# A change to a kernel

A Trainium2 kernel in Tile for eight cores. Each change is traced through the code before it is run; then its result is given, and at the end why.

## The inputs

From the reference program:

~~~python
kernel_name = 'mk_macaron_d1_jaxref_r4_0c7779'
~~~

The reference program's inputs, by name, type and shape, before any split over the cores:

~~~text
L0_attn_x: bfloat16 [4, 1024, 256]
L0_attn_W_dq: bfloat16 [256, 64]
L0_attn_W_uq: bfloat16 [64, 256]
L0_attn_W_dkv: bfloat16 [256, 64]
L0_attn_W_uk: bfloat16 [64, 256]
L0_attn_W_uv: bfloat16 [64, 256]
L0_attn_W_o: bfloat16 [256, 256]
L0_ffn_gate_weight: bfloat16 [8, 256]
L0_ffn_gate_up_proj: bfloat16 [8, 512, 256]
L0_ffn_down_proj: bfloat16 [8, 256, 256]
L0_ffn_similarity_matrix: bfloat16 [8, 8]
~~~

## The kernel

This version passes the check below. Lines that stand in the diff are not repeated here, as marked.

~~~python
from collections import deque
import numpy as np
import concourse.bass as bass
from concourse import mybir
F16 = mybir.dt.float16
BF = mybir.dt.bfloat16
F32 = mybir.dt.float32
U32 = mybir.dt.uint32
ALU = mybir.AluOpType
ACT = mybir.ActivationFunctionType
AX = mybir.AxisListType
GROUPS = [list(range(8))]
BIG = 60000.0
def input_shard_spec():
    return {"L0_attn_x": (("core_a", "core_b"), None, None)}
class K:
    pass
def load_consts(k):
    nc, cp = k.nc, k.cp
    pid = nc.partition_id()
    k.par = pid % 2
    k.bat = pid // 2
    x = k.ins["L0_attn_x"]
    k.x = cp.tile([128, 4, 256], BF, name="x")
    xv = x[0].rearrange("(t a p q) d -> p a q t d", t=4, a=2, p=2, q=64)
    nc.sync.dma_start(out=k.x[0:64], in_=xv[bass.ds(k.par, 1), 0].squeeze(0))
    nc.scalar.dma_start(out=k.x[64:128], in_=xv[bass.ds(k.par, 1), 1].squeeze(0))
    cst = np.zeros((128, 521), np.float16)
    cst[:, 0:128] = np.eye(128)
    cst[:, 256:264] = np.arange(8)
    cst[16::32, 264] = 1.0
    for s in range(2):
        for r in range(32):
            cst[r::32, 265 + 128 * s + 32 * s + r : 265 + 128 * s + 128 : 64] = 1.0
    cc = cp.tile([128, 521], F16, name="cst")
    nc.sync.dma_start(out=cc[:], in_=nc.inline_tensor(cst, name="c_cst")[:, :])
    k.id16 = cc[:, 0:128]
    k.sel = cc[:, 265:521].rearrange("p (s n) -> p s n", s=2)
    k.idb = cp.tile([128, 128], BF, name="idb")
    nc.vector.tensor_copy(k.idb[:], k.id16)
    k.mhalf = cp.tile([128, 4], F32, name="mhalf")
    nc.vector.memset(k.mhalf[:], -0.5)
    warm = cp.tile([128, 4], F32, name="warm")
    nc.scalar.activation(warm[:], k.mhalf[:], ACT.Silu)
    k.negmx = cp.tile([128, 2, 8, 128], F16, name="negmx")
    nc.vector.memset(k.negmx[:], 0.0)
    k.Vaug = cp.tile([128, 8, 16, 17], F16, name="Vaug")
    nc.vector.memset(k.Vaug[:, :, :, 16:17], 1.0)
    k.P = []
    for T in range(4):
        p = cp.tile([128, 4, 1024], F16, name=f"P{T}")
        nc.vector.memset(p[:, :, 0:64], 0.0)
        k.P.append(p)
    k.Wuk = cp.tile([64, 16, 32], BF, name="Wukp")
# ... lines 55 to 75 stand in the diff
    k.wgT = cp.tile([128, 8, 2, 512], BF, name="wgT")
    k.wdT = cp.tile([128, 8, 2, 256], BF, name="wdT")
    k.cc = cc
    k.id32 = cp.tile([8, 8], F32, name="id32")
    nc.vector.tensor_copy(k.id32[:], k.id16[0:8, 0:8])
    k.iota8 = cp.tile([128, 8], F32, name="iota8")
    nc.vector.tensor_copy(k.iota8[:], cc[:, 256:264])
    k.kbias = cp.tile([128, 1], F32, name="kbias")
    nc.vector.tensor_copy(k.kbias[:], cc[:, 264:265])
# ... lines 85 to 95 stand in the diff
    m = np.zeros((2, 128, 768), np.float16)
    q, kk = np.arange(64)[:, None], np.arange(128)[None, :]
    for p in range(2):
        one = np.where(kk > 64 * p + q, -BIG, 0.0).astype(np.float16)
        m[p, :, 384:512] = np.tile(one, (2, 1))
        for s in range(2):
            m[p, :, 512 + 128 * s : 640 + 128 * s] = np.tile(one[32 * s : 32 * s + 32], (4, 1))
    k.mask = cp.tile([128, 768], F16, name="mask")
    mt = nc.inline_tensor(m, name="c_mask")
    nc.sync.dma_start(out=k.mask[:], in_=mt[bass.ds(k.par, 1), :, :].squeeze(0))
# ... lines 106 to 121 stand in the diff
    )
def transpose_expert(k, e):
    nc = k.nc
    pg = k.mm.tile([128, 2, 512], BF, tag="mm", name="pg")
    for hk in range(2):
        for t in range(4):
            nc.tensor.transpose(pg[:, hk, 128 * t : 128 * t + 128], k.wg[e][:, t, 128 * hk : 128 * hk + 128], k.idb[:])
    if e % 3 == 2:
        nc.vector.tensor_copy(k.wgT[:, e], pg[:])
    else:
        nc.scalar.copy(k.wgT[:, e], pg[:])
def transpose_down(k, e):
    nc = k.nc
    pd = k.mm.tile([128, 2, 2, 256], BF, tag="mm", name="pd")
    for i in range(2):
        for fk in range(2):
            for t in range(2):
                nc.tensor.transpose(
                    pd[:, i, fk, 128 * t : 128 * t + 128], k.wdn[e + i][:, t, 128 * fk : 128 * fk + 128], k.idb[:]
# ... lines 141 to 229 stand in the diff
    nc.tensor.matmul(pc[:], lhsT=k.ones[:], rhs=oh[:], start=True, stop=True)
    cnt = wp.tile([16, 8], F32, name=name + "cnt")
    nc.vector.tensor_reduce(cnt[:], pc.rearrange("p t e -> p e t"), axis=AX.X, op=ALU.add)
    allc = wp.tile([16, 8, 8], F32, name=name + "allc")
    with k.tc.collective(replica_groups=GROUPS, shared_outs=[allc[:]], sems=1) as cc:
        inc = cc.remote_dma_broadcast_einops(allc[:], cnt[:], remote_sem=cc.sems[0], repeat="R p f -> S p R f")
        cc.wait_inc(cc.sems[0], inc, acquire=[allc[:]])
# ... lines 237 to 275 stand in the diff
    for s, off in ((0, 0), (1, 256)):
        for fh in range(2):
            for hk in range(2):
                nc.tensor.matmul(
                    p[s][:, 256 * fh : 256 * fh + 256],
                    lhsT=k.wgT[:, e, hk, off + 128 * fh : off + 128 * fh + 128],
                    rhs=xT[:, hk, :],
                    start=hk == 0,
                    stop=hk == 1,
                )
    ho = hu[:, e].rearrange("p a b -> p (a b)")
    if silu:
        sg = wp.tile([128, 512], F32, name="th", bufs=3)
# ... lines 289 to 298 stand in the diff
    wb = wp.tile([128, 8, 256], F16, name="wb", bufs=2)
    for q in range(4):
# ... lines 301 to 328 stand in the diff
    for hk in range(2):
        nc.tensor.matmul(pc[:], lhsT=k.Wd[:, hk], rhs=ln.hi[:, hk, :], start=hk == 0, stop=hk == 1)
    nc.vector.tensor_copy(cT[:, c], pc[:])
def exchange_c(k, cT, c, crecv):
    with k.tc.collective(replica_groups=GROUPS, shared_outs=[crecv[:]], sems=1) as cc:
        inc = cc.remote_dma_broadcast_einops(
            crecv[:], cT[0:64, c], remote_sem=cc.sems[0], repeat="R p f -> S p R f"
        )
        cc.wait_inc(cc.sems[0], inc, acquire=[crecv[:]])
def build_kv(k, crecv, c):
    nc, wp = k.nc, k.wp
    kvx = wp.tile([64, 4, 2, 64], F16, name="kvx", bufs=2)
    rv = crecv.rearrange("p (b r) f -> p b r f", r=2)[:, bass.ds(k.bat, 1)].squeeze(1)
    nc.gpsimd.tensor_copy(
        kvx.rearrange("p j r t -> p r j t"), rv.rearrange("p r (j t) -> p r j t", t=64)
    )
    kf = kvx.rearrange("p j r t -> p (j r t)")
    for T in range(4):
        pk = k.mm.tile([128, 512], F32, tag="mm", name="pk")
        nc.tensor.matmul(
            pk[:], lhsT=k.Wuk[:, 4 * T : 4 * T + 4].rearrange("p h d -> p (h d)"), rhs=kf[:], start=True, stop=True
        )
        nc.scalar.activation(k.KT[:, T, 512 * c : 512 * c + 512], pk[:], ACT.Identity, bias=k.kbias[:])
    for q in range(2):
        pv = k.mm.tile([128, 2, 256], F32, tag="mm", name="pv")
        for i in range(2):
            o = 256 * q + 128 * i
            nc.tensor.matmul(pv[:, i], lhsT=kf[:, o : o + 128], rhs=k.wuv[:], start=True, stop=True)
        i = 4 * c + 2 * q
        nc.vector.tensor_copy(k.Vaug[:, i : i + 2, :, 0:16], pv.rearrange("p i (h d) -> p i h d", d=16))
def queries(k, cT, J, Ts, negate, name):
    nc = k.nc
    c, o, n = J // 2, 128 * (J % 2), len(Ts)
    pq = k.sm.tile([128, n, 128], F32, tag="sm", name="pq")
    for x, T in enumerate(Ts):
        nc.tensor.matmul(
            pq[:, x],
            lhsT=k.Wuq[64:128, 4 * T : 4 * T + 4].rearrange("p h d -> p (h d)"),
            rhs=cT[64:128, c, o : o + 128],
            start=x == 0,
            stop=x == n - 1 and not negate,
            skip_group_check=True,
        )
    if negate:
        for x, T in enumerate(Ts):
            for jj in range(2):
                nc.tensor.matmul(
                    pq[:, x, 64 * jj : 64 * jj + 64],
                    lhsT=k.negmx[:, T // 2, 2 * J + jj, :],
                    rhs=k.id16[:, 64 * (T % 2) : 64 * (T % 2) + 64],
                    start=False,
                    stop=x == n - 1 and jj == 1,
                    skip_group_check=True,
                )
    Q = k.wp.tile([128, n, 128], F16, name=name, bufs=2)
    nc.scalar.copy(Q[:], pq[:])
    return Q
def row_max(k, Q1, J, Tp):
    nc, wp = k.nc, k.wp
    for jj in range(2):
        j = 2 * J + jj
        n = (j + 1) * 128
        chunks = [(s, min(512, n - s)) for s in range(0, n, 512)]
        mt = wp.tile([128, 4], F32, name="mt", bufs=2)
        for s, w in chunks:
            for gp in range(2):
                ps = [k.mm.tile([128, 512], F32, tag="mm", name="p1") for _ in range(2)]
                for i in range(2):
                    g = 2 * gp + i
                    for th in range(2):
                        T = 2 * Tp + th
                        nc.tensor.matmul(
                            ps[i][64 * th : 64 * th + 64, 0:w],
                            lhsT=Q1[32 * g : 32 * g + 32, T, 64 * jj : 64 * jj + 64],
                            rhs=k.KT[32 * g : 32 * g + 32, T, s : s + w],
                            start=True,
                            stop=True,
                            skip_group_check=True,
# ... lines 407 to 426 stand in the diff
    segs = [(2 * J + 1, 64, 64)] + [(i, 0, 128) for i in range(2 * J, -1, -1)]
    dst = 64
    for si, ss in enumerate([segs[0:4], segs[4:8]]):
        if not ss:
            continue
        w = sum(s[2] for s in ss)
        for gp in range(2):
            ps = [k.mm.tile([128, 512], F32, tag="mm", name="p2") for _ in range(2)]
            col = 0
            for i, q0, n in ss:
                for y in range(2):
                    g = 2 * gp + y
                    nc.tensor.matmul(
                        ps[y][:, col : col + n],
                        lhsT=k.KT[32 * g : 32 * g + 32, T, 128 * i : 128 * i + 128],
                        rhs=Q2[32 * g : 32 * g + 32, x, q0 : q0 + n],
                        start=col == 0,
                        stop=True,
                        skip_group_check=True,
                    )
                col += n
            if si == 0:
                for hf in range(2):
                    for y in range(2):
                        r = slice(64 * gp + 32 * y, 64 * gp + 32 * y + 32)
                        nc.tensor.matmul(
                            ps[y][:, 0:128],
                            lhsT=k.maskr[r, hf],
                            rhs=k.sel[r, hf],
                            start=False,
                            stop=True,
                            skip_group_check=True,
                        )
            for y in range(2):
                nc.scalar.activation(k.P[T][:, 2 * gp + y, dst : dst + w], ps[y][:, 0:w], ACT.Exp)
            yield
        dst += w
def attn_out(k, J):
    nc, wp = k.nc, k.wp
    av = k.sm.tile([128, 16, 17], F32, tag="sm", name="av")
    for T in range(4):
        for g in range(4):
            h = 4 * T + g
            for b in range(2 * J + 2):
                i = 2 * J + 1 - b
                nc.tensor.matmul(
                    av[:, h],
                    lhsT=k.P[T][:, g, 128 * b : 128 * b + 128],
                    rhs=k.Vaug[:, i, h],
                    start=(h == 0 and b == 0),
                    stop=b == 2 * J + 1,
                    skip_group_check=True,
                )
        if T % 2:
            yield
    rc = wp.tile([128, 16, 1], F32, name="rc", bufs=2)
    nc.vector.reciprocal(rc[:], av[:, :, 16:17])
    at = wp.tile([128, 16, 16], F16, name="at", bufs=2)
    nc.vector.tensor_tensor(at[:], av[:, :, 0:16], rc.to_broadcast([128, 16, 16]), ALU.mult)
    af = at.rearrange("p h d -> p (h d)")
    yield
    pt = k.sm.tile([128, 2, 128], F16, tag="sm", name="atp")
    for kt in range(2):
        nc.tensor.transpose(pt[:, kt], af[:, 128 * kt : 128 * kt + 128], k.id16)
    aT = wp.tile([128, 2, 128], F16, name="aT", bufs=2)
    nc.vector.tensor_copy(aT[:], pt[:])
    yield
    po = k.sm.tile([128, 256], F32, tag="sm", name="po")
    for kt in range(2):
        nc.tensor.matmul(po[:], lhsT=aT[:, kt], rhs=k.wo[:, kt], start=kt == 0, stop=kt == 1)
# ... lines 497 to 503 stand in the diff
        while aux:
            try:
                next(aux[0])
                return
            except StopIteration:
                aux.popleft()
    def maxima(J, Tp):
        if Tp == 0 and J not in Q1:
            Q1[J] = queries(k, cT, J, range(4), False, "Q1")
        yield from row_max(k, Q1[J], J, Tp)
    def exps(J, Tp):
        Q2 = queries(k, cT, J, (2 * Tp, 2 * Tp + 1), True, "Q2")
        for x in range(2):
            yield from scores_exp(k, Q2, J, 2 * Tp + x, x)
    for t in range(len(stages) + 2):
        units = []
        if t < len(stages):
            J, Tp = stages[t]
            n = 8 if J >= 2 else 4
            g = maxima(J, Tp)
            units += [((i + 0.5) / n, g) for i in range(n)]
        if 0 < t <= len(stages):
            J, Tp = stages[t - 1]
            n = 8 if J >= 2 else 4
            g = exps(J, Tp)
            units += [(0.3 + 0.7 * (i + 0.5) / n, g) for i in range(n)]
        if t > 1 and stages[t - 2][1] == 1:
            aux.append(attn_out(k, stages[t - 2][0]))
        aux.extend(extra.get(t, ()))
        for _, g in sorted(units, key=lambda u: u[0]):
            next(g)
# ... lines 535 to 552 stand in the diff
    k.tc, k.nc, k.ins, k.outs = tc, nc, ins, outs
    PS = bass.MemoryType.PSUM
    with (
        tc.tile_pool(name="cp", bufs=1) as cp,
        tc.tile_pool(name="wp", bufs=1) as wp,
        tc.tile_pool(name="mmp", bufs=6, space=PS) as mm,
        tc.tile_pool(name="smp", bufs=2, space=PS) as sm,
    ):
        k.cp, k.wp, k.mm, k.sm = cp, wp, mm, sm
        load_consts(k)
        k.x1 = cp.tile([128, 4, 256], F32, name="x1")
        k.x2 = cp.tile([128, 4, 256], F32, name="x2")
# ... lines 565 to 645 stand in the diff
~~~

## The check

Each version is built for the chip and then run in the instruction-level simulator with its race detector on. The run must end, and the outputs must be finite and agree with the reference within bounds. A version can fail by a data race, a semaphore race, a deadlock, NaN or inf, wrong values, a read of memory that it has not written, or a refusal by the build. The simulator fills memory that was never written with NaN and refuses most reads of bytes that still belong to an earlier tile. Tile gives a tile its slot at its first write; tiles of one tag take their slots in the order in which the code first writes them, while other ready work may be reordered; a deadlock over slots is found when the kernel is built.

## Change 1, to the kernel above

~~~diff
--- before.py
+++ after.py
@@ -55,21 +55,20 @@
     k.Wuq = cp.tile([128, 16, 32], BF, name="Wuqp")
     nc.vector.memset(k.Wuk[:], 0.0)
     nc.vector.memset(k.Wuq[:], 0.0)
+    k.zero = cp.tile([128, 512], F16, name="zero")
+    nc.vector.memset(k.zero[:], 0.0)
     g, d = k.ins["L0_ffn_gate_up_proj"], k.ins["L0_ffn_down_proj"]
     gw = cp.tile([8, 256], BF, name="gw")
+    nc.scalar.dma_start(out=gw[:], in_=k.ins["L0_ffn_gate_weight"][:, :])
     k.wg, k.wdn = [], []
-    for e in range(8):
-        eng = nc.sync if e % 2 == 0 else nc.scalar
-        wn = k.wp.tile([128, 4, 256], BF, name="wng", bufs=8)
-        eng.dma_start(out=wn[:], in_=g[e].rearrange("(t p) h -> p t h", p=128))
-        k.wg.append(wn)
-        if e == 0:
-            nc.scalar.dma_start(out=gw[:], in_=k.ins["L0_ffn_gate_weight"][:, :])
-    for e in range(8):
-        eng = nc.sync if e % 2 == 0 else nc.scalar
-        wn = k.wp.tile([128, 2, 256], BF, name="wnd", bufs=8)
-        eng.dma_start(out=wn[:], in_=d[e].rearrange("(t p) f -> p t f", p=128))
-        k.wdn.append(wn)
+    for e in range(0, 8, 2):
+        wn = k.wp.tile([128, 2, 4, 256], BF, name="wng", bufs=4)
+        nc.sync.dma_start(out=wn[:], in_=g[e : e + 2].rearrange("e (t p) h -> p e t h", p=128))
+        k.wg += [wn[:, 0], wn[:, 1]]
+    for e in range(0, 8, 4):
+        wn = k.wp.tile([128, 4, 2, 256], BF, name="wnd", bufs=2)
+        nc.sync.dma_start(out=wn[:], in_=d[e : e + 4].rearrange("e (t p) f -> p e t f", p=128))
+        k.wdn += [wn[:, i] for i in range(4)]
     k.sim = cp.tile([8, 8], BF, name="sim")
     nc.sync.dma_start(out=k.sim[:], in_=k.ins["L0_ffn_similarity_matrix"][:, :])
     k.gw = gw
@@ -85,11 +84,20 @@
     k.ones = cp.tile([128, 16], F16, name="ones")
     nc.vector.memset(k.ones[:], 1.0)
 def gate_T(k):
-    nc = k.nc
-    k.gT = k.cp.tile([128, 2, 8], BF, name="gT")
-    gp = k.sm.tile([128, 2, 8], BF, tag="sm", name="gp")
-    for hk in range(2):
-        nc.tensor.transpose(gp[:, hk], k.gw[:, 128 * hk : 128 * hk + 128], k.idb[0:8, 0:8])
+    nc, cp = k.nc, k.cp
+    mean = cp.tile([8, 1], F32, name="gmean")
+    nc.vector.tensor_reduce(mean[:], k.gw[:], axis=AX.X, op=ALU.add)
+    nc.vector.tensor_scalar(mean[:], mean[:], 1.0 / 256, None, ALU.mult)
+    gc = cp.tile([8, 256], F32, name="gc")
+    nc.vector.tensor_scalar(gc[:], k.gw[:], mean[:], None, ALU.subtract)
+    gh = cp.tile([8, 2, 256], F16, name="gh")
+    nc.vector.tensor_copy(gh[:, 0], gc[:])
+    nc.vector.tensor_tensor(gh[:, 1], gc[:], gh[:, 0], ALU.subtract)
+    k.gT = cp.tile([128, 2, 2, 8], F16, name="gT")
+    gp = k.sm.tile([128, 2, 2, 8], F16, tag="sm", name="gp")
+    for i in range(2):
+        for hk in range(2):
+            nc.tensor.transpose(gp[:, i, hk], gh[:, i, 128 * hk : 128 * hk + 128], k.id16[0:8, 0:8])
     nc.vector.tensor_copy(k.gT[:], gp[:])
 def attn_consts(k):
     nc, cp = k.nc, k.cp
@@ -106,16 +114,16 @@
     k.mrow = k.mask[:, 0:512]
     k.maskr = k.mask[:, 512:768].rearrange("p (s n) -> p s n", s=2)
     k.Wd = cp.tile([128, 2, 128], BF, name="Wdc")
-    nc.sync.dma_start(out=k.Wd[:, :, 0:64], in_=k.ins["L0_attn_W_dkv"].rearrange("(t p) c -> p t c", p=128))
-    nc.scalar.dma_start(out=k.Wd[:, :, 64:128], in_=k.ins["L0_attn_W_dq"].rearrange("(t p) c -> p t c", p=128))
+    nc.gpsimd.dma_start(out=k.Wd[:, :, 0:64], in_=k.ins["L0_attn_W_dkv"].rearrange("(t p) c -> p t c", p=128))
+    nc.gpsimd.dma_start(out=k.Wd[:, :, 64:128], in_=k.ins["L0_attn_W_dq"].rearrange("(t p) c -> p t c", p=128))
     wuk = cp.tile([64, 256], BF, name="wuk")
     wuq = cp.tile([128, 256], BF, name="wuq")
     k.wuv = cp.tile([64, 256], BF, name="wuv")
     nc.sync.dma_start(out=wuk[:], in_=k.ins["L0_attn_W_uk"][:, :])
-    nc.scalar.dma_start(out=wuq[64:128, :], in_=k.ins["L0_attn_W_uq"][:, :])
+    nc.sync.dma_start(out=wuq[64:128, :], in_=k.ins["L0_attn_W_uq"][:, :])
     nc.sync.dma_start(out=k.wuv[:], in_=k.ins["L0_attn_W_uv"][:, :])
     k.wo = cp.tile([128, 2, 256], BF, name="wo")
-    nc.scalar.dma_start(out=k.wo[:], in_=k.ins["L0_attn_W_o"].rearrange("(t p) c -> p t c", p=128))
+    nc.sync.dma_start(out=k.wo[:], in_=k.ins["L0_attn_W_o"].rearrange("(t p) c -> p t c", p=128))
     nc.gpsimd.tensor_copy(k.Wuk[:, :, 0:16], wuk.rearrange("p (h d) -> p h d", d=16))
     nc.gpsimd.tensor_scalar(
         k.Wuq[64:128, :, 0:16], wuq[64:128, :].rearrange("p (h d) -> p h d", d=16), 0.25, 1.0, ALU.mult, ALU.mult
@@ -141,89 +149,116 @@
                 )
     nc.vector.tensor_copy(k.wdT[:, e : e + 2], pd[:])
 class LN:
-    def __init__(self, k, src, c):
+    def __init__(self, k, src, ts):
         nc, wp = k.nc, k.wp
-        self.k, self.src, self.c = k, src, c
-        mv = self.mv = wp.tile([128, 2, 2], F32, name="mv", bufs=2)
-        for t in range(2):
+        self.k = k
+        mv = wp.tile([128, 2, 2], F32, name="mv", bufs=2)
+        for i, t in enumerate(ts):
             st = wp.tile([128, 6], F32, name="st", bufs=2)
-            nc.vector.bn_stats(st[:], src[:, 2 * c + t])
-            nc.vector.bn_aggr(mv[:, t], st[:])
+            nc.vector.bn_stats(st[:], src[:, t])
+            nc.vector.bn_aggr(mv[:, i], st[:])
         rs = self.rs = wp.tile([128, 2], F32, name="rs", bufs=2)
         ve = wp.tile([128, 2], F32, name="ve", bufs=2)
         nc.vector.tensor_scalar(ve[:], mv[:, :, 1], 1e-5, None, ALU.add)
         nc.gpsimd.tensor_tensor(rs[:], ve[:], k.mhalf[:, 0:2], ALU.pow)
         self.xh = wp.tile([128, 2, 256], F16, name="xh", bufs=2)
-        for t in range(2):
+        for i, t in enumerate(ts):
             nc.vector.tensor_scalar(
-                self.xh[:, t], src[:, 2 * c + t], mv[:, t, 0:1], rs[:, t : t + 1], ALU.subtract, ALU.mult
+                self.xh[:, i], src[:, t], mv[:, i, 0:1], rs[:, i : i + 1], ALU.subtract, ALU.mult
             )
     def high(self):
-        self.hi = self._transposed(self.xh, "hT")
+        self.hi = transposed(self.k, self.xh, F16, "hT")
         return self
-    def _transposed(self, xh, name):
-        k, nc = self.k, self.k.nc
-        pt = k.sm.tile([128, 2, 256], F16, tag="sm", name="lnpt")
-        xT = k.wp.tile([128, 2, 256], F16, name=name, bufs=2)
-        for hk in range(2):
-            for t in range(2):
-                nc.tensor.transpose(pt[:, hk, 128 * t : 128 * t + 128], xh[:, t, 128 * hk : 128 * hk + 128], k.id16)
-        nc.vector.tensor_copy(xT[:], pt[:])
-        return xT
-    def residue(self):
+def transposed(k, xh, dt, name, bufs=2):
+    nc = k.nc
+    pt = k.sm.tile([128, 2, 256], dt, tag="sm", name="lnpt")
+    xT = k.wp.tile([128, 2, 256], dt, name=name, bufs=bufs)
+    for hk in range(2):
+        for t in range(2):
+            nc.tensor.transpose(
+                pt[:, hk, 128 * t : 128 * t + 128],
+                xh[:, t, 128 * hk : 128 * hk + 128],
+                k.id16 if dt == F16 else k.idb[:],
+            )
+    nc.vector.tensor_copy(xT[:], pt[:])
+    return xT
+class Route:
+    def __init__(self, k, src, ts, c, W, oh):
+        self.k, self.src, self.ts, self.c, self.W, self.oh = k, src, ts, c, W, oh
+    def split(self):
         k, nc, wp = self.k, self.k.nc, self.k.wp
-        self.xl = wp.tile([128, 2, 256], F16, name="xl", bufs=1)
+        if self.src.dtype == BF:
+            return
+        t0, t1 = self.ts
+        assert t1 > t0
+        pair = self.src[:, t0 : t1 + 1 : t1 - t0]
+        self.hl = wp.tile([128, 2, 2, 256], F16, name="hl", bufs=1)
+        nc.gpsimd.tensor_copy(self.hl[:, 0], pair)
+        nc.gpsimd.tensor_tensor(self.hl[:, 1], pair, self.hl[:, 0], ALU.subtract)
+    def turn(self):
+        k = self.k
+        if self.src.dtype == BF:
+            t0, t1 = self.ts
+            self.xT = [transposed(k, self.src[:, t0 : t1 + 1 : t1 - t0], BF, "rT")]
+        else:
+            self.xT = [transposed(k, self.hl[:, i], F16, "rT") for i in range(2)]
+    def choose(self):
+        k, nc, wp, c, oh = self.k, self.k.nc, self.k.wp, self.c, self.oh
+        lg = k.sm.tile([128, 2, 8], F32, tag="sm", name="lg")
+        terms = [(x, i) for x in self.xT for i in range(2)]
         for t in range(2):
-            xf = wp.tile([128, 256], F32, name="xf", bufs=2)
-            nc.vector.tensor_scalar(
-                xf[:], self.src[:, 2 * self.c + t], self.mv[:, t, 0:1], self.rs[:, t : t + 1], ALU.subtract, ALU.mult
-            )
-            nc.vector.tensor_tensor(self.xl[:, t], xf[:], self.xh[:, t], ALU.subtract)
-    def low(self):
-        self.lo = self._transposed(self.xl, "lT")
-def route(k, ln, c, W, oh):
-    nc, wp = k.nc, k.wp
-    lg = k.sm.tile([128, 2, 8], F32, tag="sm", name="lg")
-    for t in range(2):
-        n = 0
-        for xT in (ln.hi, ln.lo):
-            for hk in range(2):
-                nc.tensor.matmul(
-                    lg[:, t], lhsT=xT[:, hk, 128 * t : 128 * t + 128], rhs=k.gT[:, hk], start=n == 0, stop=n == 3
-                )
-                n += 1
-    ls = wp.tile([128, 2, 8], F32, name="ls", bufs=2)
-    nc.vector.tensor_copy(ls[:], lg[:])
-    mx = wp.tile([128, 2, 8], F32, name="mx8", bufs=2)
-    ix = wp.tile([128, 2, 8], U32, name="ix8", bufs=2)
-    for t in range(2):
-        nc.vector.max(mx[:, t], ls[:, t])
-    for t in range(2):
-        nc.vector.max_index(ix[:, t], mx[:, t], ls[:, t])
-    w12 = wp.tile([128, 2, 2], F32, name="w12", bufs=2)
-    df = wp.tile([128, 2], F32, name="df", bufs=2)
-    nc.vector.tensor_tensor(df[:], mx[:, :, 1], mx[:, :, 0], ALU.subtract)
-    th = wp.tile([128, 2], F32, name="rth", bufs=2)
-    nc.scalar.activation(th[:], df[:], ACT.Tanh, scale=0.5)
-    ixf = wp.tile([128, 2, 2], F32, name="ixf", bufs=2)
-    nc.vector.tensor_copy(ixf[:], ix[:, :, 0:2])
-    io = k.iota8.unsqueeze(1).to_broadcast([128, 2, 8])
-    nc.vector.tensor_tensor(
-        oh[:, 2 * c : 2 * c + 2], io, ixf[:, :, 0:1].to_broadcast([128, 2, 8]), ALU.is_equal
-    )
-    oh2 = wp.tile([128, 2, 8], F32, name="oh2", bufs=2)
-    nc.vector.tensor_tensor(oh2[:], io, ixf[:, :, 1:2].to_broadcast([128, 2, 8]), ALU.is_equal)
-    nc.vector.tensor_scalar(w12[:, :, 0], th[:], -1.0, 1.0, ALU.mult, ALU.add)
-    nc.vector.tensor_scalar(w12[:, :, 1], th[:], 1.0, None, ALU.add)
-    dn = wp.tile([128, 2], F32, name="dn", bufs=2)
-    nc.vector.tensor_tensor(dn[:], w12[:, :, 0], w12[:, :, 1], ALU.add)
-    nc.vector.tensor_scalar(dn[:], dn[:], 1e-12, None, ALU.max)
-    nc.vector.reciprocal(dn[:], dn[:])
-    nc.vector.tensor_tensor(w12[:], w12[:], dn.unsqueeze(2).to_broadcast([128, 2, 2]), ALU.mult)
-    nc.vector.tensor_tensor(oh2[:], oh2[:], w12[:, :, 1:2].to_broadcast([128, 2, 8]), ALU.mult)
-    wa = wp.tile([128, 2, 8], F32, name="wa", bufs=2)
-    nc.vector.tensor_tensor(wa[:], oh[:, 2 * c : 2 * c + 2], w12[:, :, 0:1].to_broadcast([128, 2, 8]), ALU.mult)
-    nc.vector.tensor_tensor(W[:, 2 * c : 2 * c + 2], wa[:], oh2[:], ALU.add)
+            n = 0
+            for xT, i in terms:
+                for hk in range(2):
+                    nc.tensor.matmul(
+                        lg[:, t],
+                        lhsT=xT[:, hk, 128 * t : 128 * t + 128],
+                        rhs=k.gT[:, i, hk],
+                        start=n == 0,
+                        stop=n == 2 * len(terms) - 1,
+                    )
+                    n += 1
+        ls = wp.tile([128, 2, 8], F32, name="ls", bufs=2)
+        nc.vector.tensor_copy(ls[:], lg[:])
+        mx = self.mx = wp.tile([128, 2, 8], F32, name="mx8", bufs=2)
+        ix = wp.tile([128, 2, 8], U32, name="ix8", bufs=2)
+        for t in range(2):
+            nc.vector.max(mx[:, t], ls[:, t])
+        for t in range(2):
+            nc.vector.max_index(ix[:, t], mx[:, t], ls[:, t])
+        ixf = self.ixf = wp.tile([128, 2, 2], F32, name="ixf", bufs=2)
+        nc.vector.tensor_copy(ixf[:], ix[:, :, 0:2])
+        self.io = k.iota8.unsqueeze(1).to_broadcast([128, 2, 8])
+        nc.vector.tensor_tensor(
+            oh[:, 2 * c : 2 * c + 2], self.io, ixf[:, :, 0:1].to_broadcast([128, 2, 8]), ALU.is_equal
+        )
+    def weigh(self, rs, WT):
+        k, nc, wp, c = self.k, self.k.nc, self.k.wp, self.c
+        df = wp.tile([128, 2], F32, name="df", bufs=2)
+        nc.gpsimd.tensor_tensor(df[:], self.mx[:, :, 1], self.mx[:, :, 0], ALU.subtract)
+        nc.gpsimd.tensor_tensor(df[:], df[:], rs[:], ALU.mult)
+        th = wp.tile([128, 2], F32, name="rth", bufs=2)
+        nc.scalar.activation(th[:], df[:], ACT.Tanh, scale=0.5)
+        oh2 = wp.tile([128, 2, 8], F32, name="oh2", bufs=2)
+        nc.vector.tensor_tensor(oh2[:], self.io, self.ixf[:, :, 1:2].to_broadcast([128, 2, 8]), ALU.is_equal)
+        w12 = wp.tile([128, 2, 2], F32, name="w12", bufs=2)
+        nc.gpsimd.tensor_scalar(w12[:, :, 0], th[:], -1.0, 1.0, ALU.mult, ALU.add)
+        nc.gpsimd.tensor_scalar(w12[:, :, 1], th[:], 1.0, None, ALU.add)
+        dn = wp.tile([128, 2], F32, name="dn", bufs=2)
+        nc.gpsimd.tensor_tensor(dn[:], w12[:, :, 0], w12[:, :, 1], ALU.add)
+        nc.gpsimd.tensor_scalar(dn[:], dn[:], 1e-12, None, ALU.max)
+        nc.vector.reciprocal(dn[:], dn[:])
+        nc.gpsimd.tensor_tensor(w12[:], w12[:], dn.unsqueeze(2).to_broadcast([128, 2, 2]), ALU.mult)
+        nc.gpsimd.tensor_tensor(oh2[:], oh2[:], w12[:, :, 1:2].to_broadcast([128, 2, 8]), ALU.mult)
+        wa = wp.tile([128, 2, 8], F32, name="wa", bufs=2)
+        nc.gpsimd.tensor_tensor(
+            wa[:], self.oh[:, 2 * c : 2 * c + 2], w12[:, :, 0:1].to_broadcast([128, 2, 8]), ALU.mult
+        )
+        nc.gpsimd.tensor_tensor(self.W[:, 2 * c : 2 * c + 2], wa[:], oh2[:], ALU.add)
+        pw = k.sm.tile([8, 2, 128], F16, tag="sm", name="pw")
+        for t in range(2):
+            nc.tensor.transpose(pw[:, t], self.W[:, 2 * c + t], k.id16)
+        nc.vector.tensor_copy(WT[:, 256 * c : 256 * c + 256], pw.rearrange("p t q -> p (t q)"))
 def primary_exchange(k, oh, name):
     nc, wp = k.nc, k.wp
     pc = k.sm.tile([16, 4, 8], F32, tag="sm", name="pc")
@@ -237,39 +272,33 @@
     tot = wp.tile([8, 8], F32, name=name + "tot")
     nc.vector.tensor_reduce(tot[:], allc[0:8].rearrange("p r e -> p e r"), axis=AX.X, op=ALU.add)
     prim = wp.tile([8, 8], F32, name=name + "prim")
-    nc.vector.tensor_scalar(prim[:], tot[:], 0.5, None, ALU.is_gt)
+    nc.gpsimd.tensor_scalar(prim[:], tot[:], 0.5, None, ALU.is_gt)
     pen = wp.tile([8, 8], F32, name=name + "pen")
-    nc.vector.tensor_scalar(pen[:], prim[:], -1.0, 1e30, ALU.add, ALU.mult)
+    nc.gpsimd.tensor_scalar(pen[:], prim[:], -1.0, 1e30, ALU.add, ALU.mult)
     sm = wp.tile([8, 8], F32, name=name + "sm")
-    nc.vector.tensor_tensor(sm[:], k.sim[:], prim[:], ALU.mult)
-    nc.vector.tensor_tensor(sm[:], sm[:], pen[:], ALU.add)
+    nc.gpsimd.tensor_tensor(sm[:], k.sim[:], prim[:], ALU.mult)
+    nc.gpsimd.tensor_tensor(sm[:], sm[:], pen[:], ALU.add)
     bm = wp.tile([8, 8], F32, name=name + "bm")
     bi = wp.tile([8, 8], U32, name=name + "bi")
     nc.vector.max(bm[:], sm[:])
     nc.vector.max_index(bi[:], bm[:], sm[:])
     bj = wp.tile([8, 1], F32, name=name + "bj")
-    nc.vector.tensor_copy(bj[:], bi[:, 0:1])
+    nc.gpsimd.tensor_copy(bj[:], bi[:, 0:1])
     pself = wp.tile([8, 8], F32, name=name + "pself")
-    nc.vector.tensor_tensor(pself[:], prim[:], k.id32[:], ALU.mult)
+    nc.gpsimd.tensor_tensor(pself[:], prim[:], k.id32[:], ALU.mult)
     own = wp.tile([8, 1], F32, name=name + "own")
     nc.vector.tensor_reduce(own[:], pself[:], axis=AX.X, op=ALU.add)
     cond = wp.tile([8, 1], F32, name=name + "cond")
-    nc.vector.tensor_scalar(cond[:], bm[:, 0:1], 0.7, None, ALU.is_ge)
+    nc.gpsimd.tensor_scalar(cond[:], bm[:, 0:1], 0.7, None, ALU.is_ge)
     nown = wp.tile([8, 1], F32, name=name + "nown")
-    nc.vector.tensor_scalar(nown[:], own[:], -1.0, -1.0, ALU.add, ALU.mult)
-    nc.vector.tensor_tensor(cond[:], cond[:], nown[:], ALU.mult)
+    nc.gpsimd.tensor_scalar(nown[:], own[:], -1.0, -1.0, ALU.add, ALU.mult)
+    nc.gpsimd.tensor_tensor(cond[:], cond[:], nown[:], ALU.mult)
     mj = wp.tile([8, 8], F32, name=name + "mj")
     nc.vector.scalar_tensor_tensor(mj[:], k.iota8[0:8, :], bj[:, 0:1], k.id32[:], ALU.is_equal, ALU.subtract)
     nc.vector.scalar_tensor_tensor(mj[:], mj[:], cond[:, 0:1], k.id32[:], ALU.mult, ALU.add)
-    mb = wp.tile([8, 8, 128], F16, name=name + "mb")
-    nc.vector.tensor_scalar(mb[:], mj.unsqueeze(2).to_broadcast([8, 8, 128]), 0.25, None, ALU.mult)
+    mb = wp.tile([8, 8], F16, name=name + "mb")
+    nc.vector.tensor_scalar(mb[:], mj[:], 0.25, None, ALU.mult)
     return mb
-def weights_T(k, W, c, WT):
-    nc = k.nc
-    pw = k.sm.tile([8, 2, 128], F16, tag="sm", name="pw")
-    for t in range(2):
-        nc.tensor.transpose(pw[:, t], W[:, 2 * c + t], k.id16)
-    nc.vector.tensor_copy(WT[:, 256 * c : 256 * c + 256], pw.rearrange("p t q -> p (t q)"))
 def moe_gu(k, xT, hu, e, silu):
     nc, wp = k.nc, k.wp
     p = [k.mm.tile([128, 512], F32, tag="mm", name=n) for n in ("g", "u")]
@@ -289,10 +318,13 @@
         nc.scalar.activation(sg[:], p[0][:], ACT.Silu)
         nc.vector.scalar_tensor_tensor(ho, sg[:], 2.0, p[1][:], ALU.mult, ALU.mult)
         return
-    th = wp.tile([128, 512], F32, name="th", bufs=3)
+    th = wp.tile([128, 512], F16, name="thh", bufs=2)
     nc.scalar.activation(th[:], p[0][:], ACT.Tanh, scale=0.5)
-    hg = wp.tile([128, 512], F32, name="hg", bufs=2)
-    nc.vector.scalar_tensor_tensor(hg[:], th[:], 1.0, p[0][:], ALU.add, ALU.mult)
+    gs = wp.tile([128, 512], F16, name="gs", bufs=2)
+    nc.scalar.copy(gs[:], p[0][:])
+    hg = wp.tile([128, 512], F16, name="hg", bufs=2)
+    nc.gpsimd.tensor_tensor(hg[:], th[:], gs[:], ALU.mult)
+    nc.gpsimd.tensor_tensor(hg[:], hg[:], gs[:], ALU.add)
     nc.vector.tensor_tensor(ho, hg[:], p[1][:], ALU.mult)
 def moe_wb(k, mb, WT, c):
     nc, wp = k.nc, k.wp
@@ -301,28 +333,31 @@
         pb = k.mm.tile([128, 2, 256], F32, tag="mm", name="pb")
         for i in range(2):
             nc.tensor.matmul(
-                pb[:, i], lhsT=mb[:, 2 * q + i, :], rhs=WT[:, 256 * c : 256 * c + 256], start=True, stop=True
+                pb[:, i], lhsT=mb[:, 2 * q + i : 2 * q + i + 1].to_broadcast([8, 128]), rhs=WT[:, 256 * c : 256 * c + 256], start=True, stop=True
             )
         nc.scalar.copy(wb[:, 2 * q : 2 * q + 2], pb[:])
     return wb
-def moe_down(k, hu, wb, c, src, dst):
+def moe_hw(k, hu, wb, on_pool):
     nc, wp = k.nc, k.wp
-    acc = k.sm.tile([128, 2, 256], F32, tag="sm", name="acc")
+    hw = [None] * 8
+    for e in sorted(range(8), key=lambda e: e not in on_pool):
+        hw[e] = wp.tile([128, 2, 256], F16, name=f"hw{e}", bufs=1)
+        eng = nc.gpsimd if e in on_pool else nc.vector
+        eng.tensor_tensor(hw[e][:], hu[:, e], wb[:, e].unsqueeze(1).to_broadcast([128, 2, 256]), ALU.mult)
+    return hw
+def moe_down(k, hw, i, out, res):
+    nc = k.nc
+    acc = k.sm.tile([128, 256], F32, tag="sm", name="acc")
     for e in range(8):
-        hw = wp.tile([128, 2, 256], F16, name="hw", bufs=8)
-        eng = nc.gpsimd if e >= 6 else nc.vector
-        eng.tensor_tensor(hw[:], hu[:, e], wb[:, e].unsqueeze(1).to_broadcast([128, 2, 256]), ALU.mult)
-        for t in range(2):
-            for fk in range(2):
-                nc.tensor.matmul(
-                    acc[:, t],
-                    lhsT=hw[:, fk, 128 * t : 128 * t + 128],
-                    rhs=k.wdT[:, e, fk, :],
-                    start=(e == 0 and t == 0 and fk == 0),
-                    stop=(e == 7 and fk == 1),
-                    skip_group_check=True,
-                )
-    nc.vector.tensor_tensor(dst, acc[:], src[:, 2 * c : 2 * c + 2], ALU.add)
+        for fk in range(2):
+            nc.tensor.matmul(
+                acc[:],
+                lhsT=hw[e][:, fk, 128 * i : 128 * i + 128],
+                rhs=k.wdT[:, e, fk, :],
+                start=e == 0 and fk == 0,
+                stop=e == 7 and fk == 1,
+            )
+    nc.vector.tensor_tensor(out, acc[:], res, ALU.add)
 def project_c(k, ln, c, cT):
     nc = k.nc
     pc = k.sm.tile([128, 256], F32, tag="sm", name="pcT")
@@ -407,20 +442,18 @@
                         )
                 for i in range(2):
                     g = 2 * gp + i
-                    if s + w < n:
-                        nc.vector.tensor_reduce(mt[:, g : g + 1], ps[i][:, 0:w], axis=AX.X, op=ALU.max, negate=True)
-                    else:
-                        junk = wp.tile([128, 512], F16, name="junk", bufs=2)
-                        nc.vector.tensor_tensor_reduce(
-                            out=junk[:, 0:w],
-                            in0=ps[i][:, 0:w],
-                            in1=k.mrow[:, 512 - w : 512],
-                            scale=-1.0,
-                            scalar=mt[:, g : g + 1] if s else 3.0e38,
-                            op0=ALU.add,
-                            op1=ALU.min,
-                            accum_out=k.negmx[:, Tp, j, 32 * g + 16 : 32 * g + 17],
-                        )
+                    whole = s + w == n
+                    junk = wp.tile([128, 512], F16, name="junk", bufs=2)
+                    nc.vector.tensor_tensor_reduce(
+                        out=junk[:, 0:w],
+                        in0=ps[i][:, 0:w],
+                        in1=k.mrow[:, 512 - w : 512] if whole else k.zero[:, 0:w],
+                        scale=-1.0,
+                        scalar=mt[:, g : g + 1] if s else 3.0e38,
+                        op0=ALU.add,
+                        op1=ALU.min,
+                        accum_out=k.negmx[:, Tp, j, 32 * g + 16 : 32 * g + 17] if whole else mt[:, g : g + 1],
+                    )
                 yield
 def scores_exp(k, Q2, J, T, x):
     nc = k.nc
@@ -497,7 +530,7 @@
     nc.vector.tensor_tensor(k.x2[:, J], po[:], k.x1[:, J], ALU.add)
     yield
 def attention(k, cT, extra):
-    stages = [(J, Tp) for J in range(4) for Tp in range(2)]
+    stages = [(J, Tp) for J in (1, 2, 3, 0) for Tp in range(2)]
     aux = deque()
     Q1 = {}
     def step():
@@ -535,18 +568,19 @@
             step()
     while aux:
         step()
-def store(k, ot, c):
+def store(k, ot, t):
     nc, tc = k.nc, k.tc
-    ev = k.cp.tile([128, 8, 2, 256], BF, name=f"ev{c}")
+    ev = k.wp.tile([128, 8, 256], BF, name="ev", bufs=4)
     with tc.collective(replica_groups=GROUPS, shared_outs=[ev[:]], sems=1) as cc:
-        inc = cc.remote_dma_broadcast_einops(ev[:], ot[:], remote_sem=cc.sems[0], repeat="R p t f -> S p R t f")
+        inc = cc.remote_dma_broadcast_einops(ev[:], ot[:], remote_sem=cc.sems[0], repeat="R p f -> S p R f")
         cc.wait_inc(cc.sems[0], inc, acquire=[ev[:]])
-    ov = k.outs[0].rearrange("b (c t a p q) d -> c t a b q p d", c=2, t=2, a=2, p=2, q=64)
-    for t in range(2):
-        for a in range(2):
-            for b in range(4):
-                eng = nc.sync if b % 2 == 0 else nc.scalar
-                eng.dma_start(out=ov[c, t, a, b], in_=ev[64 * a : 64 * a + 64, 2 * b : 2 * b + 2, t])
+    for a in range(2):
+        eng = nc.sync if a == 0 else nc.scalar
+        for b in range(4):
+            eng.dma_start(
+                out=k.outs[0][b].rearrange("(t a p q) d -> t a q p d", t=4, a=2, p=2, q=64)[t, a],
+                in_=ev[64 * a : 64 * a + 64, 2 * b : 2 * b + 2],
+            )
 def kernel(tc, ins, outs):
     nc = tc.nc
     k = K()
@@ -565,81 +599,88 @@
         k.KT = cp.tile([128, 4, 1024], F16, name="KT")
         cT = cp.tile([128, 2, 256], F16, name="cT")
         hu = [cp.tile([128, 8, 2, 256], F16, name=f"hu{c}") for c in range(2)]
-        def router(name):
-            oh = wp.tile([128, 4, 8], F16, name=name + "oh")
-            W = wp.tile([128, 4, 8], F16, name=name + "W")
-            WT = wp.tile([8, 512], F16, name=name + "WT")
+        def router():
+            oh = wp.tile([128, 4, 8], F16, name="oh")
+            W = wp.tile([128, 4, 8], F16, name="W")
+            WT = wp.tile([8, 512], F16, name="WT")
             return oh, W, WT
-        oh, W, WT = router("m")
-        ln = [LN(k, k.x, c).high() for c in range(2)]
+        oh, W, WT = router()
         gate_T(k)
+        rt = [Route(k, k.x, (2 * c, 2 * c + 1), c, W, oh) for c in range(2)]
+        for r in rt:
+            r.turn()
+        ln = [LN(k, k.x, (0, 1)).high()]
+        for r in rt:
+            r.choose()
+        mb = primary_exchange(k, oh, "m")
+        ln.append(LN(k, k.x, (2, 3)).high())
+        for c in range(2):
+            rt[c].weigh(ln[c].rs, WT)
         for e in range(8):
             transpose_expert(k, e)
-        for e in range(2):
-            moe_gu(k, ln[0].hi, hu[0], e, True)
-        for c in range(2):
-            ln[c].residue()
-            ln[c].low()
-            route(k, ln[c], c, W, oh)
-        mb = primary_exchange(k, oh, "m")
-        for e in range(2, 8):
+        for e in range(8):
             moe_gu(k, ln[0].hi, hu[0], e, True)
         attn_consts(k)
-        for c in range(2):
-            weights_T(k, W, c, WT)
         for e in range(0, 8, 2):
             transpose_down(k, e)
-        for e in range(4):
-            moe_gu(k, ln[1].hi, hu[1], e, True)
         def mid(c):
             wb = moe_wb(k, mb, WT, c)
-            moe_down(k, hu[c], wb, c, k.x, k.x1[:, 2 * c : 2 * c + 2])
-            la = LN(k, k.x1, c).high()
+            hw = moe_hw(k, hu[c], wb, (6, 7))
+            for i in range(2):
+                moe_down(k, hw, i, k.x1[:, 2 * c + i], k.x[:, 2 * c + i])
+            la = LN(k, k.x1, (2 * c, 2 * c + 1)).high()
             project_c(k, la, c, cT)
             crecv = cp.tile([64, 8, 256], F16, name=f"crecv{c}")
             exchange_c(k, cT, c, crecv)
             return crecv
         cr0 = mid(0)
-        for e in range(4, 8):
+        for e in range(8):
             moe_gu(k, ln[1].hi, hu[1], e, True)
         build_kv(k, cr0, 0)
         cr1 = mid(1)
-        oh, W, WT = router("m")
+        oh, W, WT = router()
+        halves = [(1, 2), (0, 3)]
         ln2 = [None, None]
         def head2(c):
-            l = ln2[c] = LN(k, k.x2, c)
+            r = Route(k, k.x2, halves[c], c, W, oh)
+            l = ln2[c] = LN(k, k.x2, halves[c])
+            r.split()
             yield
             yield
             l.high()
-            l.residue()
-            yield
-            yield
-            l.low()
-            yield
-            yield
-            route(k, l, c, W, oh)
-            yield
-            yield
-            yield
-            yield
-            weights_T(k, W, c, WT)
+            yield
+            yield
+            r.turn()
+            yield
+            yield
+            r.choose()
+            yield
+            yield
+            yield
+            yield
+            r.weigh(l.rs, WT)
             yield
         def kv_b():
             build_kv(k, cr1, 1)
             yield
-        def gu_a():
-            for e in range(8):
-                moe_gu(k, ln2[0].hi, hu[0], e, False)
+        def gu_a(lo, hi, silu):
+            for e in range(lo, hi):
+                moe_gu(k, ln2[0].hi, hu[0], e, silu)
+                yield
                 yield
         with tc.manual_schedule(engines={mybir.EngineType.PE}):
-            attention(k, cT, {3: [kv_b()], 5: [head2(0)], 6: [gu_a()]})
+            attention(k, cT, {2: [kv_b()], 5: [head2(0)], 6: [gu_a(0, 6, False)]})
         for _ in head2(1):
             pass
         mb = primary_exchange(k, oh, "m")
+        for _ in gu_a(6, 8, True):
+            pass
         for e in range(8):
             moe_gu(k, ln2[1].hi, hu[1], e, True)
         for c in range(2):
             wb = moe_wb(k, mb, WT, c)
-            ot = wp.tile([128, 2, 256], BF, name="ot", bufs=2)
-            moe_down(k, hu[c], wb, c, k.x2, ot[:])
-            store(k, ot, c)
+            hw = moe_hw(k, hu[c], wb, (7,))
+            for i, t in enumerate(halves[c]):
+                ot = wp.tile([128, 256], BF, name="ot", bufs=2)
+                moe_down(k, hw, i, ot[:], k.x2[:, t])
+                store(k, ot, t)
~~~

### Trace

1. Hunks in order.
- load_consts: adds `k.zero` [128,512] F16; expert weights arrive as four `wng` tiles [128,2,4,256] and two `wnd` tiles [128,4,2,256].
- `gate_T`: centred gate as fp16 high and low parts, `gT` [128,2,2,8].
- attn_consts: some loads move to other queues.
- `LN` takes a pair `ts`; new `transposed`; new `Route` (split, turn, choose, weigh; tags `hl`, `rT`).
- primary_exchange: small ops move to GpSimd; `mb` becomes [8,8].
- `moe_gu`: fp16 tanh path (`thh`, `gs`, `hg`). `moe_wb`: broadcast lhsT. `moe_hw`/`moe_down` are split; `acc` becomes [128,256].
- row_max: one `tensor_tensor_reduce` for every chunk.
- attention: J order (1,2,3,0).
- `store`: per t, `ev` in wp with bufs=4.
- kernel body: new order, `halves = [(1, 2), (0, 3)]`, `gu_a(0, 6, False)`.

2. Weight loads. `wng` has bufs=4 and four tiles (e=0,2,4,6); `wnd` has bufs=2 and two tiles. No slot is reused. `k.wg += [wn[:, 0], wn[:, 1]]` gives [128,4,256] views, which `k.wg[e][:, t, ...]` indexes as before, and `wdn[e]` is [128,2,256]. The moved attn_consts loads write the same regions, and plain copies are legal on GpSimd or SP. Shapes agree.

3. Is routing on raw x the same function? Σ(x−μ)g = Σx(g−mean g), and rs is positive, so the top-2 order needs no rs. `weigh` multiplies the logit difference by `rs` before Tanh. `gh[:, 0]` plus `gh[:, 1]` keeps the fp32 centred gate to about 2^-21 relative. For the bf16 x, `terms` has 2 entries and the stop is at n=3; for x2 it has 4 entries and the stop is at n=7. Each t's group ends before the next `start`, so the bank-wide clear of bits harms nothing. The mathematics holds.

4. Route slices. (0,1) gives 0:2:1; (2,3) gives 2:4:1; (1,2) gives 1:3:1; (0,3) gives 0:4:3, that is 0 and 3. All are [128,2,256]. The bf16 transpose goes into a BF PSUM tile with `idb`, the fp16 one into an F16 tile with `id16`. PSUM runs are 128 elements wide and aligned; in `gp` they are 8 elements, 16 bytes. The Trainium skill requires even, word-aligned runs for 2-byte transposes, and these satisfy it.

5. Slot lives. First use: `rT` holds c=0 and c=1 in 2 slots, read by both `choose` calls. `mx8`, `ixf`, `rs` have bufs=2 and live from choose or LN to `weigh`; exactly two of each exist by then. `hT`: ln[0], ln[1], then la of mid(0) takes ln[0]'s slot, whose last reader `moe_gu(k, ln[0].hi, hu[0], e, True)` is already written. la of mid(1) is first written after ln[1]'s eight experts. ln2[0] and ln2[1] follow the two la. `hl` with bufs=1 is used by head2(0), then by head2(1) after attention. The second `router()` reuses oh, W and WT after the last `moe_wb(k, mb, WT, 1)`. No waiting cycle appears.

6. GpSimd operands. In `weigh`: mx, rs, th, w12, oh, W are all SBUF. In primary_exchange: tot, prim, k.sim, bm, bi, own are SBUF. In `moe_gu`, `gs` is first copied from `p[0]` by ScalarE, so `hg` on GpSimd reads SBUF only. `pair` is x2 in SBUF. The PSUM ban is respected. The printed GpSimd `tensor_scalar` has two ops, while some of the new ones pass None or comparisons; the Trainium skill does not say that these are refused.

7. `moe_wb` lhsT: `mb[:, e:e+1].to_broadcast([8, 128])` has a free step of 0 with K=8. The fast-weight-load column step range in the Trainium skill, -1,023 to 1,024, contains 0, and the value equals the old replicated column. The product is the same.

8. `moe_hw`: eight tags with bufs=1, in `mid` tiles 6 and 7 first on GpSimd, in the last loop only tile 7. `moe_down` for i=0 and 1 reads `hw[e][:, fk, 128*i...]` with 16 matmuls per bank, start at the first and stop at the last. mid(1) rewrites hw after mid(0)'s reads. Residual column 2c+i, or halves[c][i], matches the column order of the transposed tokens.

9. row_max. J=1: n=384 and 512, a single whole chunk each, scalar 3e38. J=2, j=4: chunk (0,512) is not whole, so in1 is `k.zero` and accum goes to `mt`, min of −score; chunk (512,128) seeds from `mt` and writes negmx. This equals the old negated max. `zero` is memset in load_consts.

10. Does J=2 read KT beyond 512 before kv_b writes it? J=2 starts at t=2, where `extra` holds kv_b. Units sort as 0.0625 maxima first: it uses chunk 0, columns 0..511. Then `step()` runs with aux = [kv_b], because no attn_out exists yet (`stages[0][1]` is 0), and builds columns 512..1023 and Vaug 4..7. Chunk 512 is the third maxima unit. The writer comes first.

11. P reuse. t=3: aux is empty after kv_b; attn_out(1) reads P0,P1 after unit 0.0625 and P2,P3 after 0.1875; exps(2,0) begins at 0.34. t=5: 16 units; attn_out(2) takes 5 steps, head2 has 2+2+2+4+1 = 11 yields, total 16. x2 columns 1 and 2 are both written by then. t=6: 4+8 = 12 units; gu_a yields 6×2 = 12 times, all consumed. t=7: the first step discards gu_a and runs attn_out(3) on P0,P1 after 0.125; the second after 0.375; exps(0,0) starts at 0.3875. The margin is thin but closed. t=8: exps(0,1) rewrites P2,P3, already read. t=9: attn_out(0) reads columns 0..255, which J=0 rewrote except 0..63, still the memset zero. Then head2(1) reads x2 columns 0 and 3. Closed.

12. PSUM slots: `av` holds one sm slot across yields while `pq` uses the other; aux runs one generator at a time, so no third long holder exists. `moe_gu` takes two of six mm slots, freed by ACT, GpSimd and DVE work that needs no later matmul.

13. `store`: four `ev` tiles in four slots, so no remote write lands on a live tile. out `[t, a]` is [64,2,256], matching `ev[64a:64a+64, 2b:2b+2]` for cores 2b and 2b+1. `ot` has bufs=2 and four uses; the third write must follow the first broadcast's source read, which Tile tracks as a tile access. The collective's internals are not printed.

14. Weighing: no certain fault is found. The riskiest access is exps(0,0) overwriting P0,P1 at t=7, closed by 12 gu_a yields against 12 units. Residual doubts are GpSimd instruction forms and `ot` reuse. The forecast is a pass.

Verdict before the run: it passes the check (chance of passing: 80 in 100).

### Result

The version was refused by the build.

~~~text
ValueError: Not enough space for pool "wp" with 89.1875 kb per partition, max_allocated=0 in MemoryType.SB. There was 89 kb per partition left
Pool allocated at kernel.py:693
~~~

## Trying a fix

The message gives pool `wp` a demand of 89.1875 kb per partition; 89 kb is what was left for it. The printed `wp` tags, each rounded up to 32 bytes, sum to that demand: 87 kb in tags of 512 bytes and larger, 2.1875 kb in small ones. The change puts `ev` into `wp` at 4 x 4 kb and adds `hl`, `rT`, `thh` and `gs` at 2 kb each. The repair must free at least 0.1875 kb. `th` still takes 3 x 2 kb, although only the silu branch uses it now and the Tanh branch has `thh`. Each `sg` has one writer and one reader inside one `moe_gu`, so two buffers suffice. Cutting `ev` would instead reuse memory that remote writes land in.

~~~diff
--- before.py
+++ after.py
@@ -315,5 +315,5 @@
     ho = hu[:, e].rearrange("p a b -> p (a b)")
     if silu:
-        sg = wp.tile([128, 512], F32, name="th", bufs=3)
+        sg = wp.tile([128, 512], F32, name="th", bufs=2)
         nc.scalar.activation(sg[:], p[0][:], ACT.Silu)
         nc.vector.scalar_tensor_tensor(ho, sg[:], 2.0, p[1][:], ALU.mult, ALU.mult)
~~~

Two `th` buffers free 2 kb, so `wp` asks for 87.1875 kb of 89 kb. The third `sg` waits for the first one's `scalar_tensor_tensor`, which needs nothing later, so no waiting cycle arises, and the manually scheduled part has no silu call. The allocation error may have hidden a fault elsewhere, such as a GpSimd comparison form, the step-0 `lhsT` or an ordering in the new attention sequence. That is the main risk; a pass is likelier. Chance of passing: 80 in 100.

The patched version passed the check.

The run confirms that 2 kb was enough and that the allocation error hid no second fault for the check. The patch cures the fault for the check; the patched version was not run on a chip. It gives up one `th` buffer, so the third `sg` of the silu path waits for the first one's read. The code shows another place: `gs` with `bufs=1` would free 1 kb, but no run tested it.

## Why change 1 failed

In Tile, tiles of one tag share `bufs` slots, while different tags of a pool add up. Before the change `ev0` and `ev1` stood in `cp`, so moving `ev` is neutral for the two pools together. The surplus is `zero`, `gc`, `gh`, the small `gmean` and the larger `gT` in `cp` plus the new `wp` tags; dropping `xl`, `xf` and `lT` and shrinking `hg`, `ot` and `mb` do not pay for them.

On a chip. The build refuses this version, so no program exists and nothing reaches a chip.

The trace in hindsight. No step formed the space total. Step 2 checked that "No slot is reused" for the weight tiles, and step 13 noted "four `ev` tiles in four slots"; both treated having enough slots as harmless and never asked whether those slots fit.

The lines left out of the print "stand in the diff", so all tiles are visible. The `cp` tiles add up to 121,578 B before rounding. Out of the roughly 208 KiB per partition that the Trainium skill gives as usable (SBUF), about 89.3 KiB is left for a `wp` of 88.7 KiB before rounding. That margin of under 1 KiB called for a sum in bytes with 32 B rounding: 121,696 and 91,328 B, already 32 B over 208 KiB. The message reports 160 B less left than this count, which the print does not explain.

Step 14's "no certain fault is found" was therefore unsupported. Its named doubts, GpSimd instruction forms and `ot` reuse, are also in the patched version and did not fail there.

To carry over. When a change moves a tile between pools and adds working tiles, sum every pool in bytes per partition, tag by tag with `bufs` and rounding of small tiles, even if the moved tile itself is neutral. In this kernel the shortage was 192 B.
